# A change to a kernel

A Trainium2 kernel in Tile for eight cores. Each change is traced through the code before it is run; then its result is given, and at the end why.

## The inputs

From the reference program:

~~~python
kernel_name = 'mk_xattn_ffn_d1_seqx_r8_7d802f'
~~~

The reference program's inputs, by name, type and shape, before any split over the cores:

~~~text
x: bfloat16 [8, 56, 128]
ctx_768: bfloat16 [8, 1500, 96]
L0_xattn_Wq: bfloat16 [128, 512]
L0_xattn_Wk: bfloat16 [96, 512]
L0_xattn_Wv: bfloat16 [96, 512]
L0_xattn_Wout: bfloat16 [512, 128]
L0_xattn_bout: bfloat16 [128]
L0_ffn_clip_x: bfloat16 [1]
L0_ffn_clip_down: bfloat16 [1]
L0_ffn_w_gate: bfloat16 [352, 128]
L0_ffn_w_up: bfloat16 [352, 128]
L0_ffn_w_down: bfloat16 [128, 352]
~~~

## The kernel

This version passes the check below.

~~~python
import struct
from concourse import bass, mybir
from concourse.libnrt import PhysicalAddress, get_dma_mask_from_physical, logical_to_physical_core_id
F32 = mybir.dt.float32
BF = mybir.dt.bfloat16
FH = mybir.dt.float16
I32 = mybir.dt.int32
ALU = mybir.AluOpType
ACT = mybir.ActivationFunctionType
AX = mybir.AxisListType
ENG = mybir.EngineType
PSUM = bass.MemoryType.PSUM
N = 56
D = 128
CD = 96
H = 8
KP = 125
NJ = 12
EPS = 1e-5
HALF = 1536.0
HK = 700
TINY = 1e-18
ONES2 = struct.unpack("f", struct.pack("I", 0x3F803F80))[0]
SHIFT = 24.0
ZLO = 1.0
ZHI = 60000.0
CORES = 8
def input_shard_spec():
    batch = (("core_a", "core_b", "hbm"), None, None)
    return {"x": batch, "ctx_768": batch}
def kernel(tc, ins, outs):
    nc = tc.nc
    sb_cm = tc.tile_pool(name="sb", bufs=1)
    wk_cm = tc.tile_pool(name="wk", bufs=2)
    sim_cm = tc.tile_pool(name="ps_sim", bufs=4, space=PSUM)
    acc_cm = tc.tile_pool(name="ps_acc", bufs=2, space=PSUM)
    tp_cm = tc.tile_pool(name="ps_tp", bufs=2, space=PSUM)
    with sb_cm as sb, wk_cm as wk, sim_cm as ps_sim, acc_cm as ps_acc, tp_cm as ps_tp:
        kernel(nc, tc, ins, outs[0], sb, wk, ps_sim, ps_acc, ps_tp)
def kernel(nc, tc, ins, out, sb, wk, ps_sim, ps_acc, ps_tp):
    pe, act, dve, pool = nc.tensor, nc.scalar, nc.vector, nc.gpsimd
    def T(shape, dt, name):
        return sb.tile(shape, dt, name=name, tag=name)
    def PT(shape, dt, name):
        return ps_tp.tile(shape, dt, name=name, tag="tp")
    def PS(shape, dt, name):
        return ps_sim.tile(shape, dt, name=name, tag="sp")
    def PA(shape, dt, name):
        return ps_acc.tile(shape, dt, name=name, tag="acc")
    M1 = T([128, CORES, 1], F32, "M1")
    M2 = T([128, CORES, 1], F32, "M2")
    oall = T([N // 2, 7, 2, D], BF, "oall")
    warm = T([128, 128], BF, "warm")
    dve.memset(warm[:].bitcast(F32), 0.0)
    dve.memset(oall[:, 0:3].rearrange("n b t d -> n (b t d)").bitcast(F32), 0.0)
    identf = T([128, 128], F32, "identf")
    pool.memset(identf[:], 1.0)
    pool.affine_select(out=identf[:], in_=identf[:], pattern=[[-1, 128]], compare_op=ALU.is_equal,
                       fill=0.0, base=0, channel_multiplier=1)
    x_sb = T([N, D], BF, "x_sb")
    xp = T([N, D], BF, "xp")
    wq = T([D, 512], BF, "wq")
    wkk = T([CD, 512], BF, "wkk")
    ctx = T([KP, NJ, CD], BF, "ctx")
    wv = T([CD, 512], BF, "wv")
    wo = T([128, 4, D], BF, "wo")
    w2 = T([128, 6, D], BF, "w2")
    wd = T([D, 352], BF, "wd")
    bb = T([N, D], BF, "bb")
    clips = T([128, 2], BF, "clips")
    with tc.collective(replica_groups=[list(range(CORES))], shared_outs=[M1[:], M2[:], oall[:]], sems=3) as cc, \
            tc.manual_schedule(engines={ENG.PE, ENG.Activation, ENG.DVE, ENG.Pool, ENG.SP}):
        nc.sync.dma_start(out=x_sb[:], in_=ins["x"][0])
        ctx_src = ins["ctx_768"][0].rearrange("(p j) d -> p j d", j=NJ)
        act.dma_start(out=wkk[:], in_=ins["L0_xattn_Wk"][:, :])
        nc.sync.dma_start(out=wq[:], in_=ins["L0_xattn_Wq"][:, :])
        nc.sync.dma_start(out=ctx[:, 0:4, :], in_=ctx_src[:, 0:4, :])
        nc.sync.dma_start(out=ctx[:, 4:12, :], in_=ctx_src[:, 4:12, :])
        nc.sync.dma_start(out=wv[:], in_=ins["L0_xattn_Wv"][:, :])
        nc.sync.dma_start(out=wo[:], in_=ins["L0_xattn_Wout"].rearrange("(c p) d -> p c d", p=128))
        for t in range(2):
            nc.sync.dma_start(out=xp[28 * t:28 * t + 28, :], in_=ins["x"][0].rearrange("(e t) d -> t e d", t=2)[t])
        for k, nm in enumerate(("L0_ffn_w_gate", "L0_ffn_w_up")):
            src = ins[nm]
            nc.sync.dma_start(out=w2[:, 3 * k:3 * k + 2, :], in_=src[0:256, :].rearrange("(c p) d -> p c d", p=128))
            nc.sync.dma_start(out=w2[:, 3 * k + 2, :], in_=src[224:352, :])
        nc.sync.dma_start(out=wd[:], in_=ins["L0_ffn_w_down"][:, :])
        act.preload_act_table_set("natural_log_exp_and_others")
        epsc = T([N, 1], F32, "epsc")
        dve.memset(epsc[:], EPS)
        epsd = T([N, 1], F32, "epsd")
        dve.memset(epsd[:], EPS * D * D)
        ident = T([128, 128], BF, "ident")
        dve.tensor_copy(ident[:], identf[:])
        identh = T([128, 128], FH, "identh")
        dve.tensor_copy(identh[:], identf[:])
        ctxT = T([CD + 1, NJ * KP], BF, "ctxT")
        dve.memset(ctxT[CD:CD + 1, 0:HK].bitcast(F32), ONES2)
        qk = T([CD + 1, 8, N], FH, "qk")
        ones112 = T([112, 1], FH, "ones112")
        ctx1 = T([KP, NJ, 98], BF, "ctx1")
        pool.memset(qk[CD:CD + 1, :, :].rearrange("p h n -> p (h n)"), -SHIFT)
        pool.memset(ctx1[:, :, CD:98], 1.0)
        pool.dma_start(out=clips[:, 0:1], in_=ins["L0_ffn_clip_x"][:].partition_broadcast(128))
        pool.dma_start(out=clips[:, 1:2], in_=ins["L0_ffn_clip_down"][:].partition_broadcast(128))
        pool.dma_start(out=bb[:], in_=ins["L0_xattn_bout"][:].partition_broadcast(N))
        pool.memset(ones112[:], 1.0)
        def heat(n, pool_of=PT):
            wps = pool_of([128, 128], F32, "wps")
            for k in range(n):
                pe.matmul(wps[:], lhsT=warm[:], rhs=warm[:], start=True, stop=True)
        heat(23, PA)
        st = T([N, 6], F32, "st")
        dve.bn_stats(out=st[:], in_=x_sb[:])
        mv = T([N, 2], F32, "mv")
        dve.bn_aggr(out=mv[:], in_=st[:])
        dve.memset(ctxT[CD:CD + 1, HK:].bitcast(F32), ONES2)
        lv = T([N, 1], F32, "lv")
        act.activation(out=lv[:], in_=mv[:, 1:2], func=ACT.Ln, bias=epsc[:])
        rs = T([N, 1], F32, "rs")
        act.activation(out=rs[:], in_=lv[:], func=ACT.Exp, scale=-0.5)
        xn = T([N, D], FH, "xn")
        dve.tensor_scalar(out=xn[:], in0=x_sb[:], scalar1=mv[:, 0:1], scalar2=rs[:], op0=ALU.subtract, op1=ALU.mult)
        pwk = PT([128, 4, CD], BF, "pwk")
        for c in range(4):
            pe.transpose(pwk[:, c, :], wkk[:, 128 * c:128 * c + 128], ident[0:CD, 0:CD])
        wkT = T([128, 4, CD], BF, "wkT")
        act.copy(wkT[:], pwk[:])
        heat(4, PA)
        def ctx_group(g, pool_of):
            pc = pool_of([CD, 4, 128], BF, "pc%d" % g)
            for k in range(4):
                pe.transpose(pc[:, k, 0:KP], ctx[:, 4 * g + k, :], ident[0:KP, 0:KP])
            return pc
        def ctx_out(copy, g, pc):
            copy(ctxT[0:CD, 500 * g:500 * g + 500].rearrange("p (j n) -> p j n", j=4), pc[:, :, 0:KP])
        pxn = PT([D, N], FH, "pxn")
        pe.transpose(pxn[:], xn[:], identh[0:N, 0:N])
        xnT = T([D, N], FH, "xnT")
        dve.tensor_copy(xnT[:].rearrange("d (t e) -> d t e", t=2), pxn[:].rearrange("d (e t) -> d t e", t=2))
        dve.memset(oall[:, 3:7].rearrange("n b t d -> n (b t d)").bitcast(F32), 0.0)
        pc0 = ctx_group(0, PS)
        pool.tensor_copy(ctx1[:, 0:4, 0:CD], ctx[:, 0:4, :])
        pool.tensor_copy(ctx1[:, 4:12, 0:CD], ctx[:, 4:12, :])
        qT = T([128, 4, N], FH, "qT")
        pq = [PT([128, 2, N], F32, "pq%d" % k) for k in range(2)]
        for c in range(4):
            pe.matmul(pq[c // 2][:, c % 2, :], lhsT=wq[:, 128 * c:128 * c + 128], rhs=xnT[:], start=True, stop=True)
        for s in range(2):
            rows = slice(64 * s, 64 * s + 64)
            dve.tensor_copy(qT[rows, 0:2], pq[0][rows])
            act.copy(qT[rows, 2:4], pq[1][rows])
        pc1 = ctx_group(1, PS)
        ctx_out(act.copy, 0, pc0)
        def fold_k(s, pool_of):
            pqk = pool_of([CD, 4, N], F32, "pqk")
            for c in range(4):
                pe.matmul(pqk[:, c, :], lhsT=wkT[64 * s:64 * s + 64, c, :], rhs=qT[64 * s:64 * s + 64, c, :],
                          start=True, stop=True)
            dve.tensor_copy(qk[0:CD, 4 * s:4 * s + 4, :], pqk[:])
        fold_k(0, PA)
        pwv = PT([128, 4, CD], BF, "pwv")
        for c in range(4):
            pe.transpose(pwv[:, c, :], wv[:, 128 * c:128 * c + 128], ident[0:CD, 0:CD])
        wvT = T([128, 4, CD], BF, "wvT")
        pc2 = ctx_group(2, PT)
        ctx_out(act.copy, 1, pc1)
        ctx_out(dve.tensor_copy, 2, pc2)
        dve.tensor_copy(wvT[:], pwv[:])
        def sims(hf, i):
            sp = PS([KP, 448], F32, "sp")
            for k in range(2):
                j = 2 * i + k
                pe.matmul(sp[:, 224 * k:224 * k + 224], lhsT=ctxT[:, KP * j:KP * j + KP],
                          rhs=qk[:, 4 * hf:4 * hf + 4, :].rearrange("p c n -> p (c n)"), start=True, stop=True)
            pr = wk.tile([KP, 448], FH, name="pr", tag="pr", bufs=8)
            act.activation(out=pr[:], in_=sp[:], func=ACT.Exp, scale=0.125)
            return pr
        def pv(acc, pr, i):
            for k in range(2):
                j = 2 * i + k
                for c in range(2):
                    lo = 224 * k + 112 * c
                    pe.matmul(acc[:, c, :], lhsT=pr[:, lo:lo + 112], rhs=ctx1[:, j, 0:97],
                              start=(j == 0 and c == 0), stop=(j == NJ - 1), skip_group_check=True)
        on = [[T([112, CD], FH, "on%d%d" % (k, c)) for c in range(2)] for k in range(2)]
        ot = [[T([CD, 112], FH, "ot%d%d" % (k, c)) for c in range(2)] for k in range(2)]
        rz = T([112, 4], F32, "rz")
        zc = T([112, 4], F32, "zc")
        bad = T([112, 4], FH, "bad")
        def scale_rows(acc, hf):
            sl = slice(2 * hf, 2 * hf + 2)
            dve.reciprocal(rz[:, sl], acc[:, :, CD])
            dve.tensor_scalar(out=zc[:, sl], in0=acc[:, :, CD], scalar1=ZHI, scalar2=None, op0=ALU.min)
            for c in range(2):
                h = 2 * hf + c
                if c == 1:
                    check_rows(acc, hf)
                dve.tensor_tensor(out=on[hf][c][:], in0=acc[:, c, 0:CD], in1=rz[:, h:h + 1].to_broadcast([112, CD]), op=ALU.mult)
        def check_rows(acc, hf):
            sl = slice(2 * hf, 2 * hf + 2)
            dve.scalar_tensor_tensor(out=bad[:, sl], in0=zc[:, sl], scalar=ZLO, in1=acc[:, :, CD],
                                     op0=ALU.max, op1=ALU.not_equal)
        def flip(hf, c, copy):
            pot = PT([CD, 112], FH, "pot%d" % c)
            pe.transpose(pot[:], on[hf][c][:], identh[0:112, 0:112])
            copy(ot[hf][c][:], pot[:])
        wvo = [T([CD, 4, D], FH, "wvo%d" % k) for k in range(2)]
        def fold_o(s):
            pw = (PA if s == 0 else PT)([CD, 4, D], F32, "pw%d" % s)
            for c in range(4):
                pe.matmul(pw[:, c, :], lhsT=wvT[64 * s:64 * s + 64, c, :], rhs=wo[64 * s:64 * s + 64, c, :],
                          start=True, stop=True)
            dve.tensor_copy(wvo[s][:], pw[:])
        def project(py, hf, c):
            for s in range(2):
                pe.matmul(py[:], lhsT=ot[hf][c][:, N * s:N * s + N], rhs=wvo[hf][:, 2 * c + s, :],
                          start=(hf + c + s == 0), stop=(hf + c + s == 3))
        xb = T([N, D], F32, "xb")
        x1 = T([N, D], F32, "x1")
        xs = T([N, 1], F32, "xs")
        xcf = T([N, D + 2], F32, "xc")
        pool.memset(xcf[:, D:D + 2], TINY)
        xc = xcf[:, 0:D]
        sq = T([N, D], F32, "sq")
        ss = T([N, 1], F32, "ss")
        lv2 = T([N, 1], F32, "lv2")
        rs2 = T([N, 1], F32, "rs2")
        sd2 = T([N, 1], F32, "sd2")
        rmr = T([N, 1], F32, "rmr")
        rm0 = T([N, 1], F32, "rm0")
        rm1 = T([N, 1], F32, "rm1")
        def residual_ln(py):
            dve.scalar_tensor_tensor(out=x1[:], in0=py[:], scalar=1.0, in1=xb[:], op0=ALU.mult, op1=ALU.add,
                                     accum_out=xs[:])
            act.activation(out=sq[:], in_=x1[:], func=ACT.Square, bias=xs[:], scale=-float(D), accum_out=ss[:])
            dve.tensor_scalar(out=xc, in0=x1[:], scalar1=float(D), scalar2=xs[:], op0=ALU.mult, op1=ALU.subtract)
            act.activation(out=lv2[:], in_=ss[:], func=ACT.Ln, bias=epsd[:], scale=1.0 / D)
            dve.tensor_reduce(out=rm0[:], in_=xcf[:], axis=AX.X, op=ALU.max, apply_absolute_value=True)
            dve.reciprocal(rmr[:], rm0[:])
            act.activation(out=sd2[:], in_=lv2[:], func=ACT.Exp, scale=0.5)
            act.activation(out=rs2[:], in_=lv2[:], func=ACT.Exp, scale=-0.5)
        amax = T([128, 6], F32, "amax")
        wsc = T([128, 6], F32, "wsc")
        winv = T([128, 6], F32, "winv")
        w2q = T([128, 6, D], FH, "w2q")
        w2d = T([128, 6, D], FH, "w2d")
        w2T = [T([D, 3, 128], FH, "w2T%d" % k) for k in range(2)]
        chalf = T([128, N], FH, "chalf")
        pool.memset(chalf[:], -HALF)
        def gu_max():
            dve.tensor_reduce(out=amax[:], in_=w2[:], axis=AX.X, op=ALU.max, apply_absolute_value=True)
        def gu_scale():
            dve.tensor_scalar(out=wsc[:], in0=amax[:], scalar1=1.0 / 127.0, scalar2=None, op0=ALU.mult)
            dve.reciprocal(winv[:], wsc[:])
        def gu_quant(c):
            pool.tensor_scalar(out=w2q[:, c, :], in0=w2[:, c, :], scalar1=winv[:, c:c + 1], scalar2=HALF,
                              op0=ALU.mult, op1=ALU.add)
        def gu_dequant(c):
            pool.tensor_scalar(out=w2d[:, c, :], in0=w2q[:, c, :], scalar1=-HALF, scalar2=wsc[:, c:c + 1],
                              op0=ALU.add, op1=ALU.mult)
        dmax = T([D, 1], F32, "dmax")
        dsc = T([D, 1], F32, "dsc")
        dinv = T([D, 1], F32, "dinv")
        dt_ = T([D, 352], FH, "dt_")
        wdq = T([D, 352], FH, "wdq")
        wdT = T([128, 3, D], FH, "wdT")
        ce = T([128, 2], F32, "ce")
        ce1 = T([128, 2], F32, "ce1")
        sg = T([128, 2], F32, "sg")
        idsc = T([128, 2, 128], F32, "idsc")
        def d_max():
            dve.tensor_reduce(out=dmax[:], in_=wd[:], axis=AX.X, op=ALU.max, apply_absolute_value=True)
        def d_scale():
            dve.tensor_scalar(out=dsc[:], in0=dmax[:], scalar1=1.0 / 127.0, scalar2=None, op0=ALU.mult)
            dve.reciprocal(dinv[:], dsc[:])
        def d_quant():
            pool.tensor_scalar(out=dt_[:], in0=wd[:], scalar1=dinv[:], scalar2=HALF, op0=ALU.mult, op1=ALU.add)
            pool.tensor_scalar(out=wdq[:], in0=dt_[:], scalar1=-HALF, scalar2=dsc[:], op0=ALU.add, op1=ALU.mult)
        act.activation(out=ce[:], in_=clips[:], func=ACT.Exp, scale=-1.0)
        pool.tensor_tensor(out=xb[:], in0=xp[:], in1=bb[:], op=ALU.add)
        pool.tensor_scalar(out=ce1[:], in0=ce[:], scalar1=1.0, scalar2=127.0, op0=ALU.add, op1=ALU.mult)
        acc0 = PA([112, 2, CD + 1], F32, "acc0")
        pr = [None] * 12
        def S(i):
            pr[i] = sims(i // 6, i % 6)
        def PV(i):
            pv(acc0 if i < 6 else acc1, pr[i], i % 6)
        for i in range(4):
            S(i)
        fold_k(1, PT)
        fold_o(0)
        fold_o(1)
        gu_max()
        gu_scale()
        dve.reciprocal(sg[:], ce1[:])
        d_max()
        d_scale()
        for c in range(6):
            gu_quant(c)
        for c in range(6):
            gu_dequant(c)
        for i in range(6):
            S(i + 4)
            PV(i)
        scale_rows(acc0, 0)
        acc1 = PA([112, 2, CD + 1], F32, "acc1")
        S(10)
        PV(6)
        S(11)
        PV(7)
        PV(8)
        PV(9)
        PV(10)
        PV(11)
        scale_rows(acc1, 1)
        flip(0, 0, act.copy)
        flip(0, 1, act.copy)
        py = PA([N, D], F32, "py")
        project(py, 0, 0)
        flip(1, 0, dve.tensor_copy)
        pbad = PS([1, 4], F32, "pbad")
        pe.matmul(pbad[:], lhsT=ones112[:], rhs=bad[:], start=True, stop=True)
        flag = T([1, 1], I32, "flag")
        dve.tensor_reduce(out=flag[:], in_=pbad[:], axis=AX.X, op=ALU.max)
        flip(1, 1, dve.tensor_copy)
        project(py, 0, 1)
        project(py, 1, 0)
        project(py, 1, 1)
        for k in range(2):
            pool.tensor_scalar(out=idsc[:, k, :], in0=identf[:], scalar1=(ce1, sg)[k][:, k:k + 1], scalar2=1.0,
                              op0=ALU.mult, op1=ALU.mult)
            if k == 0:
                d_quant()
        unsafe = nc.values_load(flag[0:1, 0:1], engines=[ENG.PE, ENG.Activation, ENG.DVE])
        heat(17)
        residual_ln(py)
        with tc.If(unsafe > 0, preferred_fallthrough_block=False):
            mx2 = T([112, 4, 3], F32, "mx2")
            mx = T([112, 4], F32, "mx")
            mrow = T([112, 4, CD + 1], FH, "mrow")
            dve.memset(mrow[:], 0.0)
            for c in range(4):
                for k in range(3):
                    ma = PS([112, 500], F32, "ma")
                    pe.matmul(ma[:], lhsT=qk[0:CD, 2 * c:2 * c + 2, :].rearrange("p h n -> p (h n)"),
                              rhs=ctxT[0:CD, 500 * k:500 * k + 500], start=True, stop=True)
                    dve.tensor_reduce(out=mx2[:, c, k:k + 1], in_=ma[:], axis=AX.X, op=ALU.max)
            dve.tensor_reduce(out=mx[:], in_=mx2[:], axis=AX.X, op=ALU.max)
            dve.tensor_scalar(out=mrow[:, :, CD], in0=mx[:], scalar1=-1.0, scalar2=None, op0=ALU.mult)
            pmr = PT([CD + 1, 4, 112], FH, "pmr")
            for c in range(4):
                pe.transpose(pmr[:, c, :], mrow[:, c, :], identh[0:112, 0:112])
            dve.tensor_copy(qk[CD:CD + 1, :, :].rearrange("p h n -> p (h n)"),
                            pmr[CD:CD + 1, :, :].rearrange("p c n -> p (c n)"))
            for hf in range(2):
                accb = PA([112, 2, CD + 1], F32, "accb%d" % hf)
                for i in range(6):
                    pv(accb, sims(hf, i), i)
                scale_rows(accb, hf)
                for c in range(2):
                    flip(hf, c, dve.tensor_copy)
            pyb = PA([N, D], F32, "pyb")
            for k in range(4):
                project(pyb, k // 2, k % 2)
            residual_ln(pyb)
        dve.tensor_tensor(out=rm1[:], in0=rmr[:], in1=sd2[:], op=ALU.mult)
        heat(1)
        def broadcast(rm, P, op, name, M, k):
            prm = PT([128, P], F32, name + "p")
            pe.matmul(prm[:], lhsT=rm[:].to_broadcast([P, 128]), rhs=idsc[0:P, k, 0:P], start=True, stop=True)
            mine = T([128, 1], F32, name)
            dve.tensor_reduce(out=mine[:], in_=prm[:], axis=AX.X, op=op)
            return cc.remote_dma_broadcast_einops(M[:], mine[:], remote_sem=cc.sems[k], repeat="R p c -> S p R c")
        def chip(name, M, k, inc, op):
            cc.wait_inc(cc.sems[k], inc, acquire=[M[:]])
            r = T([128, 1], F32, name + "r")
            dve.tensor_reduce(out=r[:], in_=M[:], axis=AX.XY, op=op)
            return r
        def inverse(r, name):
            t = T([128, 1], F32, name)
            dve.reciprocal(t[:], r[:])
            return t
        def quant(dst, src, inv, shape, name):
            t = T(shape, F32, name + "t")
            dve.tensor_scalar(out=t[:], in0=src, scalar1=inv[:], scalar2=127.0, op0=ALU.mult, op1=ALU.min)
            dve.tensor_scalar(out=dst, in0=t[:], scalar1=-128.0, scalar2=HALF, op0=ALU.max, op1=ALU.add)
        x2 = T([N, D], F32, "x2")
        dve.tensor_scalar(out=x2[:], in0=xc, scalar1=rs2[:], scalar2=None, op0=ALU.mult)
        inc1 = broadcast(rm1, N, ALU.min, "m1", M1, 0)
        px2 = PT([D, N], F32, "px2")
        pe.transpose(px2[:], x2[:], identf[0:N, 0:N])
        act.preload_act_table_set("silu_and_others")
        x2T = T([D, N], F32, "x2T")
        act.copy(x2T[:], px2[:])
        for k, copy in enumerate((dve.tensor_copy, act.copy)):
            pw2 = PS([D, 3, 128], FH, "pw2%d" % k)
            for c in range(3):
                pe.transpose(pw2[:, c, :], w2d[:, 3 * k + c, :], identh[:])
            copy(w2T[k][:], pw2[:])
        pwd = PT([128, 3, D], FH, "pwd")
        for c, lo in enumerate((0, 128, 224)):
            pe.transpose(pwd[:, c, :], wdq[:, lo:lo + 128], identh[:])
        act.copy(wdT[:], pwd[:])
        pool.memset(wdT[0:32, 2, :], 0.0)
        heat(6, PS)
        pgu = [PS([128, 3, N], F32, "pg"), PS([128, 3, N], F32, "pu")]
        for k in range(2):
            for c in range(3):
                pe.matmul(pgu[k][:, c, :], lhsT=w2T[k][:, c, :], rhs=chalf[:], start=(c == 0), stop=False,
                          skip_group_check=True)
        heat(6, PS)
        inv1 = chip("a", M1, 0, inc1, ALU.min)
        xq = T([D, N], FH, "xq")
        quant(xq[:], x2T[:], inv1, [D, N], "qa")
        sx = inverse(inv1, "sx")
        for k in range(2):
            for c in range(3):
                pe.matmul(pgu[k][:, c, :], lhsT=w2T[k][:, c, :], rhs=xq[:], start=False, stop=(c == 2),
                          skip_group_check=True)
        sl = T([128, 3, N], F32, "sl")
        hh = T([128, 3, N], F32, "hh")
        act.activation(out=sl[:], in_=pgu[0][:], func=ACT.Silu, scale=sx[:])
        dve.tensor_tensor(out=hh[:], in0=pgu[1][:], in1=sl[:], op=ALU.mult)
        po = PT([N, D], F32, "po")
        for c in range(3):
            pe.matmul(po[:], lhsT=chalf[:], rhs=wdT[:, c, :], start=(c == 0), stop=False, skip_group_check=True)
        heat(12, PA)
        rmh = T([128, 1], F32, "rmh")
        dve.tensor_reduce(out=rmh[:], in_=hh[:], axis=AX.XY, op=ALU.max, apply_absolute_value=True)
        inc2 = broadcast(rmh, 128, ALU.max, "m2", M2, 1)
        heat(14, PA)
        sh = chip("b", M2, 1, inc2, ALU.max)
        inv2 = inverse(sh, "inv2")
        hq = T([128, 3, N], FH, "hq")
        hc = T([128, 3, N], F32, "hc")
        dve.tensor_scalar(out=hc[:], in0=hh[:], scalar1=inv2[:], scalar2=127.0, op0=ALU.mult, op1=ALU.min)
        for c in range(3):
            dve.tensor_scalar(out=hq[:, c, :], in0=hc[:, c, :], scalar1=-128.0, scalar2=HALF, op0=ALU.max, op1=ALU.add)
            pe.matmul(po[:], lhsT=hq[:, c, :], rhs=wdT[:, c, :], start=False, stop=(c == 2), skip_group_check=True)
        shx = T([128, 1], F32, "shx")
        dve.tensor_tensor(out=shx[:], in0=sh[:], in1=sx[:], op=ALU.mult)
        fin = T([N, D], BF, "fin")
        dve.scalar_tensor_tensor(out=fin[:], in0=po[:], scalar=shx[0:N, :], in1=x1[:], op0=ALU.mult, op1=ALU.add)
        for arm in tc.SwitchCoreId([ENG.Pool], n=512):
            rank = arm.logical % CORES
            base = arm.logical - rank
            def phys(r):
                return logical_to_physical_core_id((base + r) % 128, arm.node_id_4 & 1, trn_type="TRN2")
            root = phys(0)
            if rank == 0:
                total = sum(bin(get_dma_mask_from_physical(phys(r), root)).count("1") for r in range(1, CORES)) * 2
                cc.wait_inc(cc.sems[2], total, acquire=[oall[:]])
            else:
                for t in range(2):
                    cc.remote_dma(oall[:, rank - 1, t, :], fin[28 * t:28 * t + 28, :], remote_sem=cc.sems[2],
                                  pid=PhysicalAddress.from_phys(root).pnc, routing_id=arm.pa.rid,
                                  dma_engine_mask=get_dma_mask_from_physical(arm.pa.phys, root))
    for t, eng in enumerate((nc.sync, nc.scalar)):
        eng.dma_start(out=out[0].rearrange("(e t) d -> t e d", t=2)[t], in_=fin[28 * t:28 * t + 28, :])
    nc.sync.dma_start(out=out[1:8].rearrange("b (n t) d -> n b t d", t=2), in_=oall[:])
~~~

## The check

Each version is built for the chip and then run in the instruction-level simulator with its race detector on. The run must end, and the outputs must be finite and agree with the reference within bounds. A version can fail by a data race, a semaphore race, a deadlock, NaN or inf, wrong values, a read of memory that it has not written, or a refusal by the build. The simulator fills memory that was never written with NaN and refuses most reads of bytes that still belong to an earlier tile. Tile gives a tile its slot at its first write; tiles of one tag take their slots in the order in which the code first writes them, while other ready work may be reordered; a deadlock over slots is found when the kernel is built.

## Change 1, to the kernel above

~~~diff
--- before.py
+++ after.py
@@ -20,6 +20,7 @@
 HALF = 1536.0
 HK = 700
 TINY = 1e-18
+CH = 112
 ONES2 = struct.unpack("f", struct.pack("I", 0x3F803F80))[0]
 SHIFT = 24.0
 ZLO = 1.0
@@ -52,7 +53,7 @@
     oall = T([N // 2, 7, 2, D], BF, "oall")
     warm = T([128, 128], BF, "warm")
     dve.memset(warm[:].bitcast(F32), 0.0)
-    dve.memset(oall[:, 0:3].rearrange("n b t d -> n (b t d)").bitcast(F32), 0.0)
+    dve.memset(oall[:].rearrange("n b t d -> n (b t d)").bitcast(F32), 0.0)
     identf = T([128, 128], F32, "identf")
     pool.memset(identf[:], 1.0)
     pool.affine_select(out=identf[:], in_=identf[:], pattern=[[-1, 128]], compare_op=ALU.is_equal,
@@ -81,10 +82,11 @@
         for t in range(2):
             nc.sync.dma_start(out=xp[28 * t:28 * t + 28, :], in_=ins["x"][0].rearrange("(e t) d -> t e d", t=2)[t])
         for k, nm in enumerate(("L0_ffn_w_gate", "L0_ffn_w_up")):
-            src = ins[nm]
-            nc.sync.dma_start(out=w2[:, 3 * k:3 * k + 2, :], in_=src[0:256, :].rearrange("(c p) d -> p c d", p=128))
-            nc.sync.dma_start(out=w2[:, 3 * k + 2, :], in_=src[224:352, :])
-        nc.sync.dma_start(out=wd[:], in_=ins["L0_ffn_w_down"][:, :])
+            src = ins[nm][:, :]
+            nc.sync.dma_start(out=w2[:, 3 * k:3 * k + 3, :],
+                              in_=bass.AP(src.tensor, src.offset, [[D, 128], [CH * D, 3], [1, D]]))
+        for lo in (0, 176):
+            nc.sync.dma_start(out=wd[:, lo:lo + 176], in_=ins["L0_ffn_w_down"][:, lo:lo + 176])
         act.preload_act_table_set("natural_log_exp_and_others")
         epsc = T([N, 1], F32, "epsc")
         dve.memset(epsc[:], EPS)
@@ -114,13 +116,15 @@
         dve.bn_stats(out=st[:], in_=x_sb[:])
         mv = T([N, 2], F32, "mv")
         dve.bn_aggr(out=mv[:], in_=st[:])
-        dve.memset(ctxT[CD:CD + 1, HK:].bitcast(F32), ONES2)
         lv = T([N, 1], F32, "lv")
         act.activation(out=lv[:], in_=mv[:, 1:2], func=ACT.Ln, bias=epsc[:])
         rs = T([N, 1], F32, "rs")
         act.activation(out=rs[:], in_=lv[:], func=ACT.Exp, scale=-0.5)
         xn = T([N, D], FH, "xn")
-        dve.tensor_scalar(out=xn[:], in0=x_sb[:], scalar1=mv[:, 0:1], scalar2=rs[:], op0=ALU.subtract, op1=ALU.mult)
+        dve.tensor_scalar(out=xn[:], in0=x_sb[:], scalar1=mv[:, 0:1], scalar2=None, op0=ALU.subtract)
+        dve.memset(ctxT[CD:CD + 1, HK:].bitcast(F32), ONES2)
+        rsd = T([N, N], FH, "rsd")
+        dve.tensor_scalar(out=rsd[:], in0=identh[0:N, 0:N], scalar1=rs[:], scalar2=None, op0=ALU.mult)
         pwk = PT([128, 4, CD], BF, "pwk")
         for c in range(4):
             pe.transpose(pwk[:, c, :], wkk[:, 128 * c:128 * c + 128], ident[0:CD, 0:CD])
@@ -129,36 +133,43 @@
         heat(4, PA)
         def ctx_group(g, pool_of):
             pc = pool_of([CD, 4, 128], BF, "pc%d" % g)
-            for k in range(4):
+            ctx_flip(g, pc, range(4))
+            return pc
+        def ctx_flip(g, pc, ks):
+            for k in ks:
                 pe.transpose(pc[:, k, 0:KP], ctx[:, 4 * g + k, :], ident[0:KP, 0:KP])
-            return pc
         def ctx_out(copy, g, pc):
             copy(ctxT[0:CD, 500 * g:500 * g + 500].rearrange("p (j n) -> p j n", j=4), pc[:, :, 0:KP])
-        pxn = PT([D, N], FH, "pxn")
-        pe.transpose(pxn[:], xn[:], identh[0:N, 0:N])
+        pxn = PT([D, N], F32, "pxn")
+        pe.matmul(pxn[:], lhsT=xn[:], rhs=rsd[:], start=True, stop=True)
         xnT = T([D, N], FH, "xnT")
         dve.tensor_copy(xnT[:].rearrange("d (t e) -> d t e", t=2), pxn[:].rearrange("d (e t) -> d t e", t=2))
-        dve.memset(oall[:, 3:7].rearrange("n b t d -> n (b t d)").bitcast(F32), 0.0)
-        pc0 = ctx_group(0, PS)
+        pc0, pc1 = [PS([CD, 4, 128], BF, "pc%d" % g) for g in range(2)]
+        ctx_flip(0, pc0, (0, 1))
         pool.tensor_copy(ctx1[:, 0:4, 0:CD], ctx[:, 0:4, :])
         pool.tensor_copy(ctx1[:, 4:12, 0:CD], ctx[:, 4:12, :])
         qT = T([128, 4, N], FH, "qT")
         pq = [PT([128, 2, N], F32, "pq%d" % k) for k in range(2)]
         for c in range(4):
             pe.matmul(pq[c // 2][:, c % 2, :], lhsT=wq[:, 128 * c:128 * c + 128], rhs=xnT[:], start=True, stop=True)
-        for s in range(2):
+        ctx_flip(0, pc0, (2, 3))
+        def keep_q(s):
             rows = slice(64 * s, 64 * s + 64)
             dve.tensor_copy(qT[rows, 0:2], pq[0][rows])
             act.copy(qT[rows, 2:4], pq[1][rows])
-        pc1 = ctx_group(1, PS)
+        def fold_k(s, pqk):
+            for c in range(4):
+                pe.matmul(pqk[c], lhsT=wkT[64 * s:64 * s + 64, c, :], rhs=qT[64 * s:64 * s + 64, c, :],
+                          start=True, stop=True)
+        keep_q(0)
         ctx_out(act.copy, 0, pc0)
-        def fold_k(s, pool_of):
-            pqk = pool_of([CD, 4, N], F32, "pqk")
-            for c in range(4):
-                pe.matmul(pqk[:, c, :], lhsT=wkT[64 * s:64 * s + 64, c, :], rhs=qT[64 * s:64 * s + 64, c, :],
-                          start=True, stop=True)
-            dve.tensor_copy(qk[0:CD, 4 * s:4 * s + 4, :], pqk[:])
-        fold_k(0, PA)
+        ctx_flip(1, pc1, (0, 1))
+        pk = [PA([CD, 2, N], F32, "pk%d" % k) for k in range(2)]
+        fold_k(0, [pk[c // 2][:, c % 2, :] for c in range(4)])
+        dve.tensor_copy(qk[0:CD, 0:2, :], pk[0][:])
+        act.copy(qk[0:CD, 2:4, :], pk[1][:])
+        keep_q(1)
+        ctx_flip(1, pc1, (2, 3))
         pwv = PT([128, 4, CD], BF, "pwv")
         for c in range(4):
             pe.transpose(pwv[:, c, :], wv[:, 128 * c:128 * c + 128], ident[0:CD, 0:CD])
@@ -277,9 +288,7 @@
         def d_quant():
             pool.tensor_scalar(out=dt_[:], in0=wd[:], scalar1=dinv[:], scalar2=HALF, op0=ALU.mult, op1=ALU.add)
             pool.tensor_scalar(out=wdq[:], in0=dt_[:], scalar1=-HALF, scalar2=dsc[:], op0=ALU.add, op1=ALU.mult)
-        act.activation(out=ce[:], in_=clips[:], func=ACT.Exp, scale=-1.0)
         pool.tensor_tensor(out=xb[:], in0=xp[:], in1=bb[:], op=ALU.add)
-        pool.tensor_scalar(out=ce1[:], in0=ce[:], scalar1=1.0, scalar2=127.0, op0=ALU.add, op1=ALU.mult)
         acc0 = PA([112, 2, CD + 1], F32, "acc0")
         pr = [None] * 12
         def S(i):
@@ -288,18 +297,17 @@
             pv(acc0 if i < 6 else acc1, pr[i], i % 6)
         for i in range(4):
             S(i)
-        fold_k(1, PT)
+        pk1 = PT([CD, 4, N], F32, "pk")
+        fold_k(1, [pk1[:, c, :] for c in range(4)])
+        dve.tensor_copy(qk[0:CD, 4:8, :], pk1[:])
         fold_o(0)
         fold_o(1)
         gu_max()
         gu_scale()
-        dve.reciprocal(sg[:], ce1[:])
         d_max()
         d_scale()
         for c in range(6):
             gu_quant(c)
-        for c in range(6):
-            gu_dequant(c)
         for i in range(6):
             S(i + 4)
             PV(i)
@@ -314,6 +322,10 @@
         PV(10)
         PV(11)
         scale_rows(acc1, 1)
+        act.activation(out=ce[:], in_=clips[:], func=ACT.Exp, scale=-1.0)
+        pool.tensor_scalar(out=ce1[:], in0=ce[:], scalar1=1.0, scalar2=127.0, op0=ALU.add, op1=ALU.mult)
+        for c in range(6):
+            gu_dequant(c)
         flip(0, 0, act.copy)
         flip(0, 1, act.copy)
         py = PA([N, D], F32, "py")
@@ -327,6 +339,7 @@
         project(py, 0, 1)
         project(py, 1, 0)
         project(py, 1, 1)
+        dve.reciprocal(sg[:], ce1[:])
         for k in range(2):
             pool.tensor_scalar(out=idsc[:, k, :], in0=identf[:], scalar1=(ce1, sg)[k][:, k:k + 1], scalar2=1.0,
                               op0=ALU.mult, op1=ALU.mult)
@@ -399,10 +412,10 @@
                 pe.transpose(pw2[:, c, :], w2d[:, 3 * k + c, :], identh[:])
             copy(w2T[k][:], pw2[:])
         pwd = PT([128, 3, D], FH, "pwd")
-        for c, lo in enumerate((0, 128, 224)):
+        for c, lo in enumerate((0, CH, 2 * CH)):
             pe.transpose(pwd[:, c, :], wdq[:, lo:lo + 128], identh[:])
         act.copy(wdT[:], pwd[:])
-        pool.memset(wdT[0:32, 2, :], 0.0)
+        pool.memset(wdT[0:128 - CH, 1:3, :], 0.0)
         heat(6, PS)
         pgu = [PS([128, 3, N], F32, "pg"), PS([128, 3, N], F32, "pu")]
         for k in range(2):
~~~

### Trace

1. The diff in order.
- `CH = 112` is a new constant.
- The `oall` memset now covers all seven blocks before the collective. The later 3:7 memset is gone.
- `w2` is loaded by one hand-built access pattern per weight. `wd` is loaded in two column halves.
- The second `ctxT` ones memset moves below `xn`. `xn` loses its `rs` factor, and a new `rsd` [56,56] FH carries it.
- `pxn` becomes an F32 matmul output, tag `tp`.
- `pc0`/`pc1` (tag `sp`) are created together and written in pairs by `ctx_flip`.
- `keep_q` splits the `qT` copies. `fold_k(0)` now fills two `acc` tiles, `pk[0]` and `pk[1]`, and `fold_k(1)` fills `pk1` on `tp`.
- `ce`, `ce1`, `sg` and `gu_dequant` move later.
- `wdT` chunks start at 0, 112, 224, and its zeroing becomes `[0:16, 1:3]`.

2. `oall`. The single memset writes 28 partitions × 1792 bf16, which is 896 F32 words per partition. The old two pieces were 768 and 1024 bf16, so the total agrees. Could a remote write land before the zeroing? The zeroing now stands ahead of `tc.collective`, earlier than the old second half. The remote writes are issued only after `fin`, and a rank's `fin` needs every core's `M1` and `M2` broadcast. That closes the question.

3. `w2` load. Source `[[D,128],[CH*D,3],[1,D]]` reads, for partition p and chunk c, row 112c+p: chunk 0 rows 0–127, chunk 1 rows 112–239, chunk 2 rows 224–351. The last row, 351, is in bounds, since the old code sliced `src[224:352, :]`. The destination `w2[:, 3k:3k+3, :]` is [128,3,128], the same shape. Repeated source rows are permitted: the Trainium skill's DMA page says a source may repeat while a destination must name each element once, and here it does. Partition is dim 0 on the SBUF side.

4. Are duplicated hidden rows counted twice? Rows 112–127 sit in chunk 0 at p 112–127 and in chunk 1 at p 0–15. Rows 224–239 sit in chunk 1 at p 112–127 and in chunk 2 at p 0–15. `wdT` chunk c at partition p holds `wdq` column 112c+p, from `wdq[:, lo:lo+128]` with lo 0, 112, 224 (end 352). `pool.memset(wdT[0:128 - CH, 1:3, :], 0.0)` kills p 0–15 of chunks 1 and 2, leaving each column once: 128 + 112 + 112 = 352. The `-HALF` correction `po += chalf.T @ wdT` uses the same zeroed rows, so it cancels exactly. The memset follows `act.copy(wdT[:], pwd[:])` and precedes the `po` matmuls, with tracked dependencies. The maximum over `hh` is unchanged by repeats.

5. `wd` in halves: columns 0–175 and 176–351 cover 352. `d_max` reads all of `wd`, so it depends on both transfers. Runs of 352 bytes cost speed only.

6. Normalisation. `pe.matmul(pxn[:], lhsT=xn[:], rhs=rsd[:])` contracts over N=56: out[d,n] = (x−mean)[n,d]·rs[n]. The output is [128,56] F32, 224 bytes in one bank, and both operands are FH. `identh` is written by DVE earlier, and `rs` comes from ACT. `rsd` adds one fp16 rounding of about 2^-12 relative to each row's scale, which shifts logits by a negligible fraction. The stored `xn` now spans x−mean, well within fp16. A value fault would need a far bigger error.

7. The `ctxT` row 96 columns 700 onward: written on DVE after `xn`, long before `sims`, whose first reader is S(0). The tail is present before S(2) needs columns 700 and up.

8. `tp` slots (2): pwk s0, pxn s1, pq0 s0, pq1 s1, pwv s0, pc2 s1, pk s1, pw1 s0. pwv waits for both DVE copies of `pq[0]`, and pc2 for both ACT copies of `pq[1]`. The second pair, `keep_q(1)`, now follows the `pk` copies. Does that close a loop? PE order: pc0 pair, pq, pc0 pair, pc1 pair, fold_k(0), pc1 pair, pwv, pc2. DVE: qT rows 0–63, copy `pk[0]`, rows 64–127. ACT: rows 0–63, ctx_out 0, copy `pk[1]`, rows 64–127. fold_k(0) needs only rows 0:64 and `wkT`; the copies need fold_k(0), and pwv needs the copies. The chain runs forward only.

9. `acc` slots (2): wps s0, wps s1, pk0 s0, pk1 s1, pw0 s0, acc0 s1, acc1 s0, py s1. The heat tiles have no reader and free after their matmuls. pw0 waits for the DVE copy of `pk[0]`, acc0 for the ACT copy of `pk[1]`; both are issued before S(0). acc1 waits for the `wvo[0]` copy, and py for `scale_rows(acc0, 0)`, placed ahead of it. In the `If`, accb0 follows acc1, accb1 follows py (read by the first `residual_ln`), and pyb follows accb0. No circular wait appears.

10. `sp` slots (4): pc0, pc1, then sp tiles. First writes follow code order. S(0) to S(3) reuse the slots of pc0 and pc1 at S(2) and S(3), after `ctx_out` 0 and 1, already issued on ACT.

11. PSUM collisions: DVE reads `pk[0]` while PE may write `pk[1]`, but the tiles are in separate banks. `pq[0]` is read only by DVE and `pq[1]` only by ACT. Could different row tiles write one bank at once? fold_k(0) uses rows 0–63 for all four matmuls and fold_k(1) uses rows 64–127 into another tile, so each bank holds one row tile at a time. Every matmul there has `start=True` and nothing accumulates, so cleared bits lose no sums.

12. `qk`: heads 0–1 come from DVE, 2–3 from ACT, 4–7 from DVE through `pk1`, row 96 from Pool. S(0) reads heads 0–3 and S(6), the first reader of 4–7, comes after `fold_k(1)`.

13. Moved scalars. `ce` is issued on ACT after S(11), `ce1` on Pool after it, `sg` on DVE before the `idsc` loop. Pool runs gu_quant, ce1, gu_dequant, idsc 0, d_quant, idsc 1; every input precedes its reader. `w2d` is first read at the `pw2` transposes. Exp at `ce` still precedes the Silu table preload.

14. Weighing: nothing found fails. The riskiest new access is the overlapping chunk layout, which a double count would break; `wdT[0:128 - CH, 1:3, :]` closes it. The remaining doubt is the builder's treatment of the hand-built `bass.AP` and small numerical drift from `rsd`. The forecast is that the version passes.

Verdict before the run: it passes the check (chance of passing: 87 in 100).

### Result

The version passed the check.

## Why change 1 passed

A near version read memory that it had not written, or went out of bounds:

~~~text
concourse.bass_interp.WorkerFailure: Worker process crashed during simulation: 1 (exit code 1), 2 (exit code 1), 3 (exit code 1), 4 (exit code 1), 5 (exit code 1), 6 (exit code 1), 7 (exit code 1), 8 (exit code 1)
Worker 1 raised RuntimeError: Attempt to read data for sbuf tensor sg_309 (id: 81) accessed memory that's uninitialized
(The other workers' errors are in this exception's `raised`, and on stderr.)
~~~

From that version to this one:

~~~diff
--- before.py
+++ after.py
@@ -340,4 +340,5 @@
         project(py, 1, 0)
         project(py, 1, 1)
+        dve.reciprocal(sg[:], ce1[:])
         for k in range(2):
             pool.tensor_scalar(out=idsc[:, k, :], in0=identf[:], scalar1=(ce1, sg)[k][:, k:k + 1], scalar2=1.0,
@@ -345,5 +346,4 @@
             if k == 0:
                 d_quant()
-        dve.reciprocal(sg[:], ce1[:])
         unsafe = nc.values_load(flag[0:1, 0:1], engines=[ENG.PE, ENG.Activation, ENG.DVE])
         heat(17)
~~~

The place that could most easily break is the table of `idsc`. The change removes the early `dve.reciprocal(sg[:], ce1[:])` that stood after `gu_scale()`, and it moves `ce` and `ce1` to after `scale_rows(acc1, 1)`. The loop `for k in range(2)` still reads `(ce1, sg)[k][:, k:k + 1]`, so its second trip, k = 1, reads `sg`.

The line that keeps this right is the re-added `dve.reciprocal(sg[:], ce1[:])` directly before that loop. It follows `ce1`, which follows `ce` from `clips`, so each value is written before its reader in code order.

The near version differs only in placing that reciprocal after the loop. There the Pool instruction for k = 1 comes first in the code and no earlier line writes `sg`, so it has no write to wait for. The message names `sg_309` as uninitialized, and all eight workers crashed; the lines that differ tie the read to `idsc` at k = 1. The deciding rule comes from the code and the message: Tile takes its dependencies from accesses in the order in which the code makes them, so a later write cannot feed an earlier read. In the kernel before the change, the early reciprocal gave this protection.

On a chip. No chip run of this version is shown, and a pass in the simulator leaves that open.

The trace in hindsight. The forecast was right. Step 13 decided it: "`sg` on DVE before the `idsc` loop", with "every input precedes its reader". That is the only line that separates this version from the near one, though step 14 named another access as the riskiest.

Step 6 is incomplete: "`rsd` adds one fp16 rounding" is true of `rsd` itself, but the step does not count the rounding at `xnT`. The old path rounded once, at `xn`, and then transposed exactly. The new path rounds at `xn`, at `rsd`, and again when `xnT`, an FH tile, is copied from the F32 `pxn`: three roundings, two of them added. The pass shows that the drift stays within the bounds.

Step 14's doubts about the hand-built `bass.AP` and about numerical drift are settled for the build and the simulator.

To carry over. When a change moves the writers of small scale tiles later, find every reader of each tile, including those chosen by an index such as `(ce1, sg)[k]`, and check that the write still comes first in the code.
